# A change to a kernel

A Trainium2 kernel in raw Bass. Each change is traced through the code before it is run; then its result is given, and at the end why.

## The inputs

The reference program's inputs, by name, type and shape:

~~~text
x: float32 [2, 1024, 256]
ctx_1024: float32 [2, 77, 256]
mask_1x1xSxS2_bk1: bool [1, 1, 1024, 77]
L0_attn_attention_mask: int32 [4, 1024]
L0_attn_Wk: float32 [256, 256]
L0_attn_bk: float32 [256]
L0_attn_Wka: float32 [256, 256]
L0_attn_bka: float32 [256]
L0_attn_Wv: float32 [256, 256]
L0_attn_bv: float32 [256]
L0_attn_gamma: float32 [256]
L0_attn_beta: float32 [256]
L0_xattn_W_q: float32 [256, 256]
L0_xattn_W_k: float32 [256, 256]
L0_xattn_W_v: float32 [256, 256]
L0_xattn_W_o: float32 [256, 256]
L0_ffn_router_w: float32 [8, 256]
L0_ffn_router_b: float32 [8]
L0_ffn_w1: float32 [8, 1024, 256]
L0_ffn_b1: float32 [8, 1024]
L0_ffn_w2: float32 [8, 256, 1024]
L0_ffn_b2: float32 [8, 256]
L0_ffn_ln_w: float32 [256]
L0_ffn_ln_b: float32 [256]
~~~

## The kernel

This version passes the check below. Parts that the changes do not touch are left out, as marked.

~~~python
from contextlib import ExitStack
import concourse.bass as bass
from concourse import mybir
F32 = mybir.dt.float32
BF16 = mybir.dt.bfloat16
F16 = mybir.dt.float16
I32 = mybir.dt.int32
U32 = mybir.dt.uint32
U8 = mybir.dt.uint8
ALU = mybir.AluOpType
ACT = mybir.ActivationFunctionType
AX = mybir.AxisListType
P = 128
B, S, D = 2, 1024, 256
T = B * S
KD = D // P
TILES = T // P
CT = 4
CHUNK = CT * P
CPB = S // CHUNK
CHUNKS = T // CHUNK
SC = 77
HEADS, DK = 16, 16
HC = P // DK
HG = 4
VW = DK + 1
E, FF = 8, 1024
KF = FF // P
TOPK = 2
SLOT_TILES = TOPK * T // P + E - 1
XS_TILES = SLOT_TILES + 1
LOW = 2 ** 11
PAIRS = TOPK * TILES
EPS = 1e-5
EPS_FFN = 1e-12
MASKED = -1e30
QUADS = HEADS // 4
STEPS = CT * QUADS
RING = 4
CARRIES = 2 * CHUNKS + 1
GROUPS = TILES // CT
def decoder_layer(nc, x, ctxT, maskT, wk, bk, wka, bka, wv, bv, gamma, beta, wq, wxk, wxv, wo,
                  rw, rb, w1, b1, w2, b2, lnw, lnb, out):
    x2_dram = nc.dram_tensor("x2_rows", [T, D], F32).ap()
    sums = nc.dram_tensor("sums", [T + P, D], F32).ap()
    def tiles(rows):
        return rows.rearrange("(t p) d -> p t d", p=P)
    x_rows, out_rows, x2_rows, sum_rows = tiles(x), tiles(out), tiles(x2_dram), tiles(sums[0:T, :])
    with ExitStack() as ctx:
        def sb(name, shape, dt=F32):
            return ctx.enter_context(nc.sbuf_tensor(name, shape, dt))
        def sem(name):
            return ctx.enter_context(nc.semaphore(name))
        W1 = sb("expert_w1", [P, E * KD * FF])
        W2 = sb("expert_w2", [P, E * KF * D])
        LATE = sb("front_weights_then_b1", [P, E * FF])
        X2 = sb("x2", [P, TILES, D])
        R = sb("work", [P, 5888])
        w1_v = W1[:, :].rearrange("p (e k f) -> p e k f", e=E, k=KD)
        w2_v = W2[:, :].rearrange("p (e k n) -> p e k n", e=E, k=KF)
        EW = KD * FF
        EARLY = 5
        def slot(n):
            t, m = (W1, n) if n < 6 else (W2, n - 6)
            return t[:, EARLY * EW + m * 1024:EARLY * EW + (m + 1) * 1024]
        def by_tile(ap):
            return ap.rearrange("p (j d) -> p j d", j=CT)
        def by_chunk(ap):
            return ap.rearrange("p (k n) -> p k n", k=KD)
# ... lines 70 to 83 left out
        off = [0]
        def late(n):
            off[0] += n
            return LATE[:, off[0] - n:off[0]]
        def late_w():
            return late(KD * D).rearrange("p (k n) -> p k n", k=KD)
        wk_s, wka_s, wv_s, wq_s, wxk_s, wxv_s, wo_s = (late_w() for _ in range(7))
        B1_EARLY = 6 * KD * D // FF
# ... lines 92 to 96 left out
        assert off[0] <= E * FF
        b1_s = LATE[:, :].rearrange("p (e f) -> p e f", e=E)
# ... lines 99 to 103 left out
        xt = R[:, 0:256]
        xtT = R[:, 256:512].rearrange("p (k q) -> p k q", k=KD)
        hb = R[:, 512:1536]
        hg = R[:, 1536:2560]
        hgT = R[:, 2560:3584].rearrange("p (k q) -> p k q", k=KF)
        yt = R[:, 3584:3840]
        b2_s = R[:, 3840:5888].rearrange("p (e d) -> p e d", e=E)
        total = W1[:, 0:TILES * D].rearrange("p (t d) -> p t d", t=TILES)
        zed = W2[:, 6656:7680].rearrange("p (j d) -> p j d", j=CT)
        fin = W2[:, 2048:6144].rearrange("p (t d) -> p t d", t=TILES)
        lnw_s = W2[:, 6144:6144 + D]
        lnb_s = W2[:, 6400:6400 + D]
        ident = sb("identity", [P, P])
# ... lines 117 to 131 left out
        OUT_NORMS = LN1, LN3
# ... lines 133 to 142 left out
        token_of = sb("token_of_slot", [P, XS_TILES], U32)
        sum_of = sb("sum_of_slot", [P, XS_TILES], U32)
        weight_of = sb("weight_of_slot", [P, XS_TILES])
        load_rows = sb("load_rows", [P, 1], U32)
        add_rows = sb("add_rows", [P, 1], U32)
        expert_of = sb("expert_of_tile", [P, XS_TILES], I32)
# ... lines 149 to 190 left out
        pa = ctx.enter_context(nc.psum_tensor("psum_a", [P, KD, 512], F32))
        pb = ctx.enter_context(nc.psum_tensor("psum_b", [P, KD, 512], F32))
        pc = ctx.enter_context(nc.psum_tensor("psum_c", [P, KD, 512], F32))
        pv = ctx.enter_context(nc.psum_tensor("psum_v", [P, 512], F32))
        pm = ctx.enter_context(nc.psum_tensor("psum_m", [P, 512], F32))
        pb_t = pb[:, :, :].rearrange("p a (b d) -> p (a b) d", d=D)
        (consts_in, weights_in, ctx_in, experts_in, late_in, b2_in, ln_in, made, mask_made,
# ... lines 198 to 201 left out
         bka_ready, carry_zero) = (sem(n) for n in (
             "consts_in weights_in ctx_in experts_in late_in b2_in ln_in made mask_made "
# ... lines 204 to 208 left out
        (route_consts, route, ex_ready, count_mm, pos_ready, pos_mm, x2_out, load_set, add_set, table_ready, base_ready, yb_ready, neg_mean_ready, shift_ready, xt_in, xt_mm, xt_ready, h_mm,
         hb_ready, hg_ready, hgT_mm, hgT_ready, y_mm, y_ready, y_out, fin_step, fin_ready, fin_out,
         route_rows) = (
            sem(n) for n in (
                "route_consts route ex_ready count_mm pos_ready pos_mm x2_out load_set add_set table_ready base_ready yb_ready neg_mean_ready shift_ready xt_in xt_mm xt_ready h_mm "
                "hb_ready hg_ready hgT_mm hgT_ready y_mm y_ready y_out fin_step fin_ready fin_out "
                "route_rows").split())
        sum_in = [sem(f"sum_in{g}") for g in range(GROUPS)]
        block = ctx.enter_context(nc.Block())
        @block.sync
        def _(sp):
            sp.dma_start(xc, x_rows[:, 0:CT, :]).then_inc(x_in, 16)
            for dst, src in ((gam, gamma), (bet, beta), (bk_s, bk), (bka_s, bka), (bv_s, bv)):
                with nc.allow_non_contiguous_dma(reason="256 values, one per partition"):
                    sp.dma_start(dst[:, :], src.rearrange("(k p) -> p k", p=P)).then_inc(consts_in, 16)
            for dst, src in ((wk_s, wk), (wka_s, wka), (wv_s, wv)):
                sp.dma_start(dst, src.rearrange("(k p) n -> p k n", p=P)).then_inc(weights_in, 16)
            sp.dma_start(ctx_s, ctxT.rearrange("(k p) n -> p k n", p=P)).then_inc(ctx_in, 16)
            sp.dma_start(mask_raw, maskT).then_inc(ctx_in, 16)
            for dst, src in ((wxk_s, wxk), (wxv_s, wxv), (wq_s, wq), (wo_s, wo)):
                sp.dma_start(dst, src.rearrange("(k p) n -> p k n", p=P)).then_inc(ctx_in, 16)
            sp.dma_start(rw_s, rw.rearrange("(k p) e -> p k e", p=P)).then_inc(ctx_in, 16)
            sp.dma_start(rb_s, rb.partition_broadcast(P)).then_inc(ctx_in, 16)
            for e in range(EARLY):
                sp.dma_start(w1_v[:, e], w1[e].rearrange("(k p) f -> p k f", p=P)).then_inc(experts_in, 16)
                sp.dma_start(w2_v[:, e], w2[e].rearrange("(k p) d -> p k d", p=P)).then_inc(experts_in, 16)
            def load_chunk(n):
                sp.wait_ge(x_free, n)
                sp.dma_start(xc, x_rows[:, bass.ds(n * CT, CT), :]).then_inc(x_in, 16)
            def store_x2(it):
                sp.wait_ge(x2_kept, it + 1)
                for rows in (x2_rows, sum_rows):
                    sp.dma_start(rows[:, bass.ds(it * CT, CT), :], X2[:, bass.ds(it * CT, CT), :]).then_inc(x2_out, 16)
            load_chunk(1)
            with sp.Fori(1, CHUNKS - 1) as it:
                load_chunk(it + 1)
                store_x2(it - 1)
            sp.wait_ge(qT_ready, CHUNKS)
            for e in range(EARLY, E):
                sp.dma_start(w1_v[:, e], w1[e].rearrange("(k p) f -> p k f", p=P)).then_inc(experts_in, 16)
            sp.dma_start(b1_s[:, 0:B1_EARLY], b1[0:B1_EARLY].partition_broadcast(P)).then_inc(late_in, 16)
            store_x2(CHUNKS - 2)
            sp.dma_start(tiles(sums)[:, TILES, :], X2[:, 0, :]).then_inc(x2_out, 16)
            sp.wait_ge(lg_ready, CHUNKS)
            store_x2(CHUNKS - 1)
            for e in range(EARLY, E):
                sp.dma_start(w2_v[:, e], w2[e].rearrange("(k p) d -> p k d", p=P)).then_inc(experts_in, 16)
            sp.dma_start(b1_s[:, B1_EARLY:E], b1[B1_EARLY:E].partition_broadcast(P)).then_inc(late_in, 16)
            sp.wait_ge(xt_mm, 1)
            sp.dma_start(R[:, 3840:5888], b2.rearrange("e d -> (e d)").partition_broadcast(P)).then_inc(b2_in, 16)
            sp.wait_ge(y_ready, SLOT_TILES)
            sp.dma_start(lnw_s, lnw.partition_broadcast(P)).then_inc(ln_in, 16)
            sp.dma_start(lnb_s, lnb.partition_broadcast(P)).then_inc(ln_in, 16)
            sp.wait_ge(y_out, 16 * SLOT_TILES)
            for g in range(GROUPS):
                sp.dma_start(total[:, g * CT:(g + 1) * CT, :], sum_rows[:, g * CT:(g + 1) * CT, :]).then_inc(sum_in[g], 16)
            for g in range(GROUPS):
                sp.wait_ge(fin_ready, g + 1)
                sp.dma_start(out_rows[:, g * CT:(g + 1) * CT, :], fin[:, g * CT:(g + 1) * CT, :]).then_inc(fin_out, 16)
            sp.wait_ge(fin_out, 16 * GROUPS)
            sp.wait_ge(xt_in, 16 * XS_TILES)
        @block.gpsimd
        def _(pool):
            pool.memset(mhalf[:, :], -0.5).then_inc(made, 1)
            pool.memset(ident[:, :], 0.0).then_inc(made, 1)
            pool.memset(eye4[:, :, :], 0.0).then_inc(made, 1)
# ... lines 275 to 286 left out
            def rsqrt(norm, count):
                pool.wait_ge(norm["var_ready"], count)
                pool.tensor_tensor(norm["rstd"][:, :], norm["veps"][:, :], mhalf[:, :], ALU.pow).then_inc(norm["rstd_ready"], 1)
            def output(it):
                rsqrt(LN3, it + 1)
                pool.wait_ge(x2_ready, it + 1)
                pool.tensor_copy(X2[:, bass.ds(it * CT, CT), :], x2c).then_inc(x2_kept, 1)
# ... lines 294 to 320 left out
            pool.affine_select(out=tri, in_=ones_m, compare_op=ALU.is_gt, fill=0.0, base=0,
                               pattern=[[1, P]], channel_multiplier=-1).then_inc(route_consts, 1)
            def load_tile(idx):
                pool.indirect_dma_start(xt, None, x2_dram, bass.IndirectOffsetOnAxis(idx, 0)).then_inc(xt_in, 16)
            def add_tile(idx):
                pool.indirect_dma_start(sums, bass.IndirectOffsetOnAxis(idx, 0), yt, None,
                                        compute_op=ALU.add).then_inc(y_out, 16)
            pool.wait_ge(table_ready, TABLES)
            pool.wait_ge(x2_out, (2 * CHUNKS + 1) * 16)
            load_tile(token_of[:, 0:1])
            pool.wait_ge(xt_mm, 1)
            load_tile(token_of[:, 1:2])
            with pool.Fori(1, SLOT_TILES) as t:
                pool.wait_ge(xt_mm, t + 1)
                pool.tensor_copy(load_rows[:, :], token_of[:, bass.ds(t + 1, 1)]).then_inc(load_set, 1)
                pool.wait_ge(x2_out, (2 * CHUNKS + 1) * 16)
                pool.wait_ge(load_set, t)
                load_tile(load_rows[:, :])
                pool.wait_ge(y_ready, t)
                pool.tensor_copy(add_rows[:, :], sum_of[:, bass.ds(t - 1, 1)]).then_inc(add_set, 1)
                pool.wait_ge(x2_out, (2 * CHUNKS + 1) * 16)
                pool.wait_ge(add_set, t)
                add_tile(add_rows[:, :])
            pool.wait_ge(y_ready, SLOT_TILES)
            add_tile(sum_of[:, SLOT_TILES - 1:SLOT_TILES])
            pool.wait_ge(xt_in, 16 * XS_TILES)
            def base(g):
                pool.tensor_tensor(fin[:, g * CT:(g + 1) * CT, :], X2[:, g * CT:(g + 1) * CT, :],
                                   lnb_s.rearrange("p (j d) -> p j d", j=1).to_broadcast([P, CT, D]),
                                   ALU.add).then_inc(base_ready, 1)
            def last_scale(g):
                rsqrt(LN2, CHUNKS + g + 1)
                pool.wait_ge(LN2["rstd_ready"], CHUNKS + g + 1)
                pool.wait_ge(neg_mean_ready, g + 1)
                pool.tensor_tensor(shift[:, :], neg_mean[:, :], LN2["rstd"][:, :], ALU.mult).then_inc(shift_ready, 1)
            pool.wait_ge(ln_in, 2 * 16)
            for g in range(GROUPS):
                base(g)
# ... lines 359 to 363 left out
        def _(act):
# ... lines 365 to 367 left out
            def normalised(n):
                act.wait_ge(hT_mm, n + 1)
                for k in range(KD):
                    last = act.activation(hT[:, k, :], pb[:, k, :], ACT.Identity, scale=gam[:, k:k + 1],
                                          bias=bet[:, k:k + 1])
                last.then_inc(hT_ready, 1)
            def keys(n):
                act.wait_ge(k_mm, n + 1)
                for k in range(KD):
                    last = act.activation(keysT[:, k, :], pb[:, k, :], ACT.Identity, bias=bk_s[:, k:k + 1])
                last.then_inc(kT_ready, 1)
            def key_weights(n):
                act.wait_ge(ka_mm, n + 1)
                for k in range(KD):
                    last = act.activation(kexp[:, k, :], pb[:, k, :], ACT.Exp, scale=D ** -0.5, bias=bka_s[:, k:k + 1])
                last.then_inc(kexp_ready, 1)
            def x1_features(n):
                act.wait_ge(x1T_mm, n + 1)
                act.activation(x1T, pb[:, :, :], ACT.Copy).then_inc(x1T_ready, 1)
            def queries(n):
                act.wait_ge(q_mm, n + 1)
                act.activation(qT, pb[:, :, :], ACT.Copy).then_inc(qT_ready, 1)
            def output_features(it):
                act.wait_ge(x2T_mm, it + 1)
                act.activation(x2T, pb[:, :, :], ACT.Copy).then_inc(x2T_ready, 1)
            def cross_attention(it, nxt, prev):
                def turned_probs(h):
                    act.wait_ge(pT_mm, it * STEPS + h + 1)
                    act.activation(probT[0:SC, h % RING], pc[0:SC, h % 2, :].rearrange("p (h q) -> p h q", h=HG),
                                   ACT.Copy).then_inc(pT_ready, 1)
                def turned_heads(j):
                    act.wait_ge(mT_mm, it * CT + j + 1)
                    act.activation(mergedT[:, j % 2], pm[:, 0:D].rearrange("p (k q) -> p k q", k=KD),
                                   ACT.Copy).then_inc(mT_ready, 1)
# ... lines 402 to 429 left out
            output_features(CHUNKS - 1)
            act.wait_ge(route, ROUTE_DIFF)
            act.activation(ex, ex, ACT.Exp).then_inc(ex_ready, 1)
            def turned_rows(n):
                act.wait_ge(xt_mm, n)
                act.activation(xtT, pm[:, 0:D].rearrange("p (k q) -> p k q", k=KD), ACT.Copy).then_inc(xt_ready, 1)
            act.preload_act_table(ACT.Gelu)
            turned_rows(1)
            with act.Fori(0, SLOT_TILES) as t:
                for n in range(2):
                    act.wait_ge(hb_ready, t * 2 + n + 1)
                    act.activation(hg[:, n * 512:(n + 1) * 512], hb[:, n * 512:(n + 1) * 512],
                                   ACT.Gelu).then_inc(hg_ready, 1)
                turned_rows(t + 2)
                act.wait_ge(hgT_mm, t * 2 + 1)
                act.activation(hgT[:, 0:KF // 2, :], pb[:, 0, :].rearrange("p (k q) -> p k q", k=KF // 2),
                               ACT.Copy).then_inc(hgT_ready, 1)
            for g in range(GROUPS):
                act.wait_ge(shift_ready, g + 1)
                for j in range(CT):
                    last = act.activation(fin[:, g * CT + j, :], fin[:, g * CT + j, :], ACT.Identity,
# ... lines 451 to 453 left out
        def _(dve):
# ... lines 455 to 471 left out
            def normalise(norm, src, dst, count, done):
                dve.wait_ge(norm["rstd_ready"], count)
                for j in range(CT):
                    last = dve.tensor_scalar(dst[:, j, :], src[:, j, :], norm["mean"][:, j:j + 1], norm["rstd"][:, j:j + 1],
                                             ALU.subtract, ALU.mult)
                last.then_inc(done, 1)
# ... lines 478 to 496 left out
            def kept_in(n):
                return bass.ds(n + 1 + (n % CPB) * CHUNKS, 1)
            def input_moments(n):
                dve.wait_ge(x_in, n * 16 + 16)
                moments(LN1, xc, EPS, n + 1)
            def input_normalise(n):
                normalise(LN1, xc, h0, n + 1, h0_ready)
# ... lines 504 to 511 left out
            def invert(n, part):
                cols = slice(part % 2 * CHUNK // 2, (part % 2 + 1) * CHUNK // 2)
                dve.reciprocal(kw[:, part // 2, cols], csum[:, part // 2, cols]).then_inc(recip_ready, 1)
            def weigh_keys(n):
                dve.wait_ge(recip_ready, n * 4 + 4)
                dve.wait_ge(kk_ready, n + 1)
                dve.tensor_tensor(kw, kw, kexp, ALU.mult).then_inc(kw_ready, 1)
# ... lines 519 to 526 left out
            def times_values(n):
                dve.wait_ge(v_mm, n * KD + KD)
                for k in range(KD):
                    last = dve.scalar_tensor_tensor(attnT[:, k, :], pb[:, k, :], bv_s[:, k:k + 1], pooled[:, k, :],
                                                    ALU.add, ALU.mult)
                last.then_inc(attn_ready, 1)
            def x1_moments(n):
                dve.wait_ge(at_mm, n + 1)
                dve.tensor_tensor(h0, pb_t, xc, ALU.add).then_inc(x_free, 1)
                dve.wait_ge(x_free, n + 1)
                moments(LN2, h0, EPS, n + 1)
            def x1_normalise(n):
                normalise(LN2, h0, x1, n + 1, x1_ready)
            def output_moments(it):
                dve.wait_ge(r2_ready, it * CT + CT)
                moments(LN3, r2, EPS, it + 1)
            def output_normalise(it):
                normalise(LN3, r2, x2c, it + 1, x2_ready)
            def route_logits(it):
                dve.wait_ge(lg_mm, it + 1)
                dve.wait_ge(x2_kept, it + 1)
                dve.tensor_tensor(logits[:, bass.ds(it * CT, CT), :], pb[:, 0, 0:CT * E].rearrange("p (j e) -> p j e", j=CT),
                                  rb_s.rearrange("p (j e) -> p j e", j=1).to_broadcast([P, CT, E]),
                                  ALU.add).then_inc(lg_ready, 1)
            def cross_attention(it, nxt, prev):
                def residual(j):
                    dve.wait_ge(x1_kept, it + 1)
                    dve.wait_ge(o_mm, it * CT + j + 1)
                    dve.tensor_tensor(r2[:, j, :], pm[:, D:2 * D], X2[:, bass.ds(it * CT + j, 1), :].rearrange("p a d -> p (a d)"),
                                      ALU.add).then_inc(r2_ready, 1)
# ... lines 557 to 628 left out
            def then(ins):
                steps[0] += 1
                ins.then_inc(route, 1)
                dve.wait_ge(route, steps[0])
            def per_e(ap):
                return ap.rearrange("p (a e) -> p a e", a=1).to_broadcast([P, TILES, E])
            def per_t(ap):
                return ap.rearrange("p (t e) -> p t e", e=1).to_broadcast([P, TILES, E])
# ... lines 637 to 712 left out
            dve.tensor_copy(sum_of[:, :], empty).then_inc(table_ready, 1)
            dve.wait_ge(table_ready, TABLES)
            assert steps[0] == ROUTE_STEPS
            dve.wait_ge(late_in, 2 * 16)
            def hidden(t, e):
                for n in range(2):
                    dve.wait_ge(h_mm, t * 2 + n + 1)
                    dve.tensor_tensor(hb[:, n * 512:(n + 1) * 512], pa[:, n, :],
                                      b1_s[:, bass.ds(e, 1), n * 512:(n + 1) * 512].rearrange("p a f -> p (a f)"),
                                      ALU.add).then_inc(hb_ready, 1)
            def copy_hgT(t):
                dve.wait_ge(hgT_mm, t * 2 + 2)
                dve.tensor_copy(hgT[:, KF // 2:KF, :],
                                pb[:, 1, :].rearrange("p (k q) -> p k q", k=KF // 2)).then_inc(hgT_ready, 1)
            def finish_tile(n, e):
                dve.wait_ge(y_mm, n)
                dve.tensor_tensor(yt, pv[:, 0:D], b2_s[:, bass.ds(e, 1), :].rearrange("p a d -> p (a d)"),
                                  ALU.add).then_inc(yb_ready, 1)
                dve.wait_ge(yb_ready, n)
                dve.tensor_scalar(yt, yt, weight_of[:, bass.ds(n - 1, 1)], None, ALU.mult).then_inc(y_ready, 1)
            def expert(t):
                return nc.values_load(expert_of[0:1, bass.ds(t, 1)], engines=[mybir.EngineType.DVE], min_val=0, max_val=E - 1,
                                      skip_runtime_bounds_check_because="the table is clamped to the experts")
            hidden(0, expert(0))
            copy_hgT(0)
            dve.wait_ge(b2_in, 16)
            with dve.Fori(1, SLOT_TILES) as t:
                hidden(t, expert(t))
                finish_tile(t, expert(t - 1))
                copy_hgT(t)
                dve.wait_ge(y_out, t * 16)
            finish_tile(SLOT_TILES, expert(SLOT_TILES - 1))
            dve.wait_ge(ln_in, 2 * 16)
            def sum_moments(g):
                dve.wait_ge(sum_in[g], 16)
                moments(OUT_NORMS[g % 2], total[:, g * CT:(g + 1) * CT, :], EPS_FFN, CHUNKS + g // 2 + 1)
# ... lines 749 to 772 left out
        def _(pe):
# ... lines 774 to 785 left out
            def project(dst, w, src, halves=range(KD)):
                for c in halves:
                    for k in range(KD):
                        last = pe.matmul(dst[:, c, :], w[:, k, c * P:(c + 1) * P], src[:, k, :], start=(k == 0),
                                         stop=(k == KD - 1))
                return last
            def to_features(dst, src):
                for j in range(CT):
                    for k in range(KD):
                        last = pe.transpose(dst[:, k, j * P:(j + 1) * P], src[:, j, k * P:(k + 1) * P], ident[:, :])
                return last
            def normalised(n):
                pe.wait_ge(h0_ready, n + 1)
                to_features(pb, h0).then_inc(hT_mm, 1)
            def keys(n):
                pe.wait_ge(hT_ready, n + 1)
                project(pb, wk_s, hT).then_inc(k_mm, 1)
            def key_weights(n):
                pe.wait_ge(kT_ready, n + 1)
                project(pb, wka_s, keysT).then_inc(ka_mm, 1)
            def values(n, half, prev=None):
                if half == 0:
                    pe.wait_ge(kexp_ready, n + 1)
                    if prev is not None:
                        pe.wait_ge(lg_ready, prev + 1)
                project(pb, wv_s, hT, [half]).then_inc(v_mm, 1)
            def turn_attention(n):
                pe.wait_ge(attn_ready, n + 1)
                for j in range(CT):
                    for k in range(KD):
                        last = pe.transpose(pb_t[:, j, k * P:(k + 1) * P], attnT[:, k, j * P:(j + 1) * P], ident[:, :])
                last.then_inc(at_mm, 1)
            def x1_features(n):
                pe.wait_ge(x1_ready, n + 1)
                to_features(pb, x1).then_inc(x1T_mm, 1)
            def queries(n):
                pe.wait_ge(x1T_ready, n + 1)
                project(pb, wq_s, x1T).then_inc(q_mm, 1)
            def output_features(it):
                pe.wait_ge(x2_ready, it + 1)
                to_features(pb, x2c).then_inc(x2T_mm, 1)
            def route_logits(it):
                pe.wait_ge(x2T_ready, it + 1)
                for j in range(CT):
                    for k in range(KD):
                        last = pe.matmul(pb[:, 0, j * E:(j + 1) * E], x2T[:, k, j * P:(j + 1) * P], rw_s[:, k, :],
                                         start=(k == 0), stop=(k == KD - 1))
                last.then_inc(lg_mm, 1)
# ... lines 834 to 865 left out
                def turn_heads(j):
                    pe.wait_ge(merged_ready, it * CT + j + 1)
                    for k in range(KD):
                        last = pe.transpose(pm[:, k * P:(k + 1) * P], merged[:, j % 2, k * P:(k + 1) * P], ident[:, :])
                    last.then_inc(mT_mm, 1)
# ... lines 871 to 939 left out
            for i in range(PAIRS):
                pe.wait_ge(pos_ready, i + 1)
                pe.matmul(pc[:, 0, 0:3 * XS_TILES].rearrange("p (m t) -> p m t", m=3), at_pos[:, i % 4, :], marks[:, :, i, :], start=(i == 0),
                          stop=(i == PAIRS - 1)).then_inc(pos_mm, 1)
            def expert(t):
                return nc.values_load(expert_of[0:1, bass.ds(t, 1)], engines=[mybir.EngineType.PE], min_val=0, max_val=E - 1,
                                      skip_runtime_bounds_check_because="the table is clamped to the experts")
            def turn_rows(n):
                pe.wait_ge(xt_in, n * 16)
                for k in range(KD):
                    last = pe.transpose(pm[:, k * P:(k + 1) * P], xt[:, k * P:(k + 1) * P], ident[:, :])
                last.then_inc(xt_mm, 1)
            def up(t, e):
                pe.wait_ge(xt_ready, t + 1)
                for n in range(2):
                    for k in range(KD):
                        last = pe.matmul(pa[:, n, :], xtT[:, k, :],
                                         w1_v[:, bass.ds(e, 1), k, n * 512:(n + 1) * 512].rearrange("p a f -> p (a f)"),
                                         start=(k == 0), stop=(k == KD - 1))
                    last.then_inc(h_mm, 1)
            def down(n, e):
                pe.wait_ge(hgT_ready, n * 2)
                for k in range(KF):
                    last = pe.matmul(pv[:, 0:D], hgT[:, k, :], w2_v[:, bass.ds(e, 1), k, :].rearrange("p a d -> p (a d)"),
                                     start=(k == 0), stop=(k == KF - 1))
                last.then_inc(y_mm, 1)
            def turn_hidden(t):
                for n in range(2):
                    pe.wait_ge(hg_ready, t * 2 + n + 1)
                    for k in range(KF // 2):
                        q = n * (KF // 2) + k
                        last = pe.transpose(pb[:, n, k * P:(k + 1) * P], hg[:, q * P:(q + 1) * P], ident[:, :])
                    last.then_inc(hgT_mm, 1)
            pe.wait_ge(table_ready, 1)
            turn_rows(1)
            pe.wait_ge(experts_in, 2 * E * 16)
            up(0, expert(0))
            turn_rows(2)
            turn_hidden(0)
            with pe.Fori(1, SLOT_TILES) as t:
                up(t, expert(t))
                down(t, expert(t - 1))
                turn_rows(t + 2)
                turn_hidden(t)
            down(SLOT_TILES, expert(SLOT_TILES - 1))
MADE = 9
ROUTE_BOTH = 12
ROUTE_DIFF = 13
ROUTE_STEPS = ROUTE_DIFF + 14 + 2 * TOPK + 3 + 2 + 5 + 2 + 3
TABLES = 4
def kernel(**inputs):
# ... lines 991 to 993 left out
    def a(name, pre="L0_"):
        return np.asarray(inputs[pre + name])
    def turned(w, *axes):
        return np.ascontiguousarray(w.transpose(*axes)) if axes else np.ascontiguousarray(w.T)
    mask = a("mask_1x1xSxS2_bk1", "").reshape(S, SC)
    arrays = {
# ... lines 1000 to 1006 left out
        "w1": turned(a("ffn_w1"), 0, 2, 1), "b1": a("ffn_b1"), "w2": turned(a("ffn_w2"), 0, 2, 1), "b2": a("ffn_b2"),
# ... lines 1008 to 1010 left out
    args = {n: nc.dram_tensor(f"in_{n}", v.shape, mybir.dt.from_np(v.dtype), kind="ExternalInput").ap()
            for n, v in arrays.items()}
    result = nc.dram_tensor("out", (T, D), F32, kind="ExternalOutput").ap()
# ... lines 1014 to 1017 left out
~~~

## The check

Each version is built for the chip and then run in the instruction-level simulator with its race detector on. The run must end, and the outputs must be finite and agree with the reference within bounds. A version can fail by a data race, a semaphore race, a deadlock, NaN or inf, wrong values, a read of memory that it has not written, or a refusal by the build. The simulator fills memory that was never written with NaN and refuses most reads of bytes that still belong to an earlier tile.

## Change 1, to the kernel above

~~~diff
--- before.py
+++ after.py
@@ -39,8 +39,10 @@
 RING = 4
 CARRIES = 2 * CHUNKS + 1
 GROUPS = TILES // CT
+W1_ROW = KD * FF + KF
+RING3 = 3
 def decoder_layer(nc, x, ctxT, maskT, wk, bk, wka, bka, wv, bv, gamma, beta, wq, wxk, wxv, wo,
-                  rw, rb, w1, b1, w2, b2, lnw, lnb, out):
+                  rw, rb, w1b, w2, b2, lnw, lnb, out):
     x2_dram = nc.dram_tensor("x2_rows", [T, D], F32).ap()
     sums = nc.dram_tensor("sums", [T + P, D], F32).ap()
     def tiles(rows):
@@ -51,18 +53,14 @@
             return ctx.enter_context(nc.sbuf_tensor(name, shape, dt))
         def sem(name):
             return ctx.enter_context(nc.semaphore(name))
-        W1 = sb("expert_w1", [P, E * KD * FF])
+        FRONT = sb("front_then_w1_ring", [P, 12 * 1024])
         W2 = sb("expert_w2", [P, E * KF * D])
-        LATE = sb("front_weights_then_b1", [P, E * FF])
+        LATE = sb("front_weights_then_tail", [P, 6924])
         X2 = sb("x2", [P, TILES, D])
         R = sb("work", [P, 5888])
-        w1_v = W1[:, :].rearrange("p (e k f) -> p e k f", e=E, k=KD)
         w2_v = W2[:, :].rearrange("p (e k n) -> p e k n", e=E, k=KF)
-        EW = KD * FF
-        EARLY = 5
         def slot(n):
-            t, m = (W1, n) if n < 6 else (W2, n - 6)
-            return t[:, EARLY * EW + m * 1024:EARLY * EW + (m + 1) * 1024]
+            return FRONT[:, n * 1024:(n + 1) * 1024]
         def by_tile(ap):
             return ap.rearrange("p (j d) -> p j d", j=CT)
         def by_chunk(ap):
@@ -88,31 +86,33 @@
         def late_w():
             return late(KD * D).rearrange("p (k n) -> p k n", k=KD)
         wk_s, wka_s, wv_s, wq_s, wxk_s, wxv_s, wo_s = (late_w() for _ in range(7))
-        B1_EARLY = 6 * KD * D // FF
         kbd = late(B * HEADS * SC).rearrange("p (b c h k) -> p b c h k", b=B, c=KD, h=HC)
         vaug = late(B * HEADS * VW).rearrange("p (b h v) -> p b h v", b=B, h=HEADS)
         ctx_s = late(KD * B * SC).rearrange("p (k n) -> p k n", k=KD)
         rw_s = late(KD * E).rearrange("p (k e) -> p k e", k=KD)
         rb_s = late(E)
-        assert off[0] <= E * FF
-        b1_s = LATE[:, :].rearrange("p (e f) -> p e f", e=E)
+        assert off[0] <= 6924
+        b2_s = LATE[:, 0:E * D].rearrange("p (e d) -> p e d", e=E)
+        fin = LATE[:, 2048:6144].rearrange("p (t d) -> p t d", t=TILES)
+        lnw_s = LATE[:, 6144:6144 + D]
+        lnb_s = LATE[:, 6400:6400 + D]
         prob = R[:, 0:1232].rearrange("p (s h k) -> p s h k", s=RING, h=HG)
         probT = R[:, 1232:3280].rearrange("p (s h q) -> p s h q", s=RING, h=HG)
         merged = R[:, 3280:3792].rearrange("p (s d) -> p s d", s=2)
         mergedT = R[:, 3792:4304].rearrange("p (s k q) -> p s k q", s=2, k=KD)
         x2T = by_chunk(R[:, 4304:5328])
-        xt = R[:, 0:256]
-        xtT = R[:, 256:512].rearrange("p (k q) -> p k q", k=KD)
-        hb = R[:, 512:1536]
-        hg = R[:, 1536:2560]
-        hgT = R[:, 2560:3584].rearrange("p (k q) -> p k q", k=KF)
-        yt = R[:, 3584:3840]
-        b2_s = R[:, 3840:5888].rearrange("p (e d) -> p e d", e=E)
-        total = W1[:, 0:TILES * D].rearrange("p (t d) -> p t d", t=TILES)
-        zed = W2[:, 6656:7680].rearrange("p (j d) -> p j d", j=CT)
-        fin = W2[:, 2048:6144].rearrange("p (t d) -> p t d", t=TILES)
-        lnw_s = W2[:, 6144:6144 + D]
-        lnb_s = W2[:, 6400:6400 + D]
+        total = R[:, 0:TILES * D].rearrange("p (t d) -> p t d", t=TILES)
+        zed = R[:, 4096:5120].rearrange("p (j d) -> p j d", j=CT)
+        w1_ring = [FRONT[:, n * W1_ROW:(n + 1) * W1_ROW] for n in range(RING3)]
+        at_front = RING3 * W1_ROW
+        hidT = [FRONT[:, at_front + n * FF:at_front + (n + 1) * FF].rearrange("p (c q) -> p c q", c=KF) for n in range(2)]
+        at_front += 2 * FF
+        xt = [FRONT[:, at_front + n * D:at_front + (n + 1) * D] for n in range(2)]
+        at_front += 2 * D
+        xtT = [FRONT[:, at_front + n * D:at_front + (n + 1) * D].rearrange("p (k q) -> p k q", k=KD) for n in range(2)]
+        at_front += 2 * D
+        yt = [FRONT[:, at_front + n * D:at_front + (n + 1) * D] for n in range(2)]
+        assert at_front + 2 * D <= 12 * 1024
         ident = sb("identity", [P, P])
         mask_b = sb("mask_bias", [P, S], BF16)
         mask_raw = slot(11)[0:SC, 0:S // 4].bitcast(U8)
@@ -194,24 +194,24 @@
         pv = ctx.enter_context(nc.psum_tensor("psum_v", [P, 512], F32))
         pm = ctx.enter_context(nc.psum_tensor("psum_m", [P, 512], F32))
         pb_t = pb[:, :, :].rearrange("p a (b d) -> p (a b) d", d=D)
-        (consts_in, weights_in, ctx_in, experts_in, late_in, b2_in, ln_in, made, mask_made,
+        (consts_in, weights_in, ctx_in, w2_in, w1_in, b2_in, ln_in, made, mask_made,
          ctx_mm, kv_made, x_in, x_free, h0_ready, hT_mm, hT_ready, k_mm, kT_ready, ka_mm, kexp_ready, started, key_sum,
          kk_ready, recip_ready, kw_ready, pooled_ready, v_mm, attn_ready, at_mm, x1_ready, x1_kept, x1T_mm, x1T_ready,
          q_mm, qT_ready, s_mm, max_ready, sub_ready, exp_ready, pT_mm, pT_ready, pv_mm, rec_ready, scale_ready,
          merged_ready, mT_mm, mT_ready, o_mm, r2_ready, x2_ready, x2_kept, x2T_mm, x2T_ready, lg_mm, lg_ready,
          bka_ready, carry_zero) = (sem(n) for n in (
-             "consts_in weights_in ctx_in experts_in late_in b2_in ln_in made mask_made "
+             "consts_in weights_in ctx_in w2_in w1_in b2_in ln_in made mask_made "
              "ctx_mm kv_made x_in x_free h0_ready hT_mm hT_ready k_mm kT_ready ka_mm kexp_ready started key_sum "
              "kk_ready recip_ready kw_ready pooled_ready v_mm attn_ready at_mm x1_ready x1_kept x1T_mm x1T_ready "
              "q_mm qT_ready s_mm max_ready sub_ready exp_ready pT_mm pT_ready pv_mm rec_ready scale_ready "
              "merged_ready mT_mm mT_ready o_mm r2_ready x2_ready x2_kept x2T_mm x2T_ready lg_mm lg_ready "
              "bka_ready carry_zero").split())
-        (route_consts, route, ex_ready, count_mm, pos_ready, pos_mm, x2_out, load_set, add_set, table_ready, base_ready, yb_ready, neg_mean_ready, shift_ready, xt_in, xt_mm, xt_ready, h_mm,
-         hb_ready, hg_ready, hgT_mm, hgT_ready, y_mm, y_ready, y_out, fin_step, fin_ready, fin_out,
+        (route_consts, route, ex_ready, count_mm, pos_ready, pos_mm, x2_out, table_ready, base_ready, yb_ready, neg_mean_ready, shift_ready, xt_in, xt_mm, xt_ready, h_mm,
+         hT_made, y_mm, y_ready, y_out, fin_step, fin_ready, fin_out,
          route_rows) = (
             sem(n) for n in (
-                "route_consts route ex_ready count_mm pos_ready pos_mm x2_out load_set add_set table_ready base_ready yb_ready neg_mean_ready shift_ready xt_in xt_mm xt_ready h_mm "
-                "hb_ready hg_ready hgT_mm hgT_ready y_mm y_ready y_out fin_step fin_ready fin_out "
+                "route_consts route ex_ready count_mm pos_ready pos_mm x2_out table_ready base_ready yb_ready neg_mean_ready shift_ready xt_in xt_mm xt_ready h_mm "
+                "hT_made y_mm y_ready y_out fin_step fin_ready fin_out "
                 "route_rows").split())
         sum_in = [sem(f"sum_in{g}") for g in range(GROUPS)]
         block = ctx.enter_context(nc.Block())
@@ -229,9 +229,6 @@
                 sp.dma_start(dst, src.rearrange("(k p) n -> p k n", p=P)).then_inc(ctx_in, 16)
             sp.dma_start(rw_s, rw.rearrange("(k p) e -> p k e", p=P)).then_inc(ctx_in, 16)
             sp.dma_start(rb_s, rb.partition_broadcast(P)).then_inc(ctx_in, 16)
-            for e in range(EARLY):
-                sp.dma_start(w1_v[:, e], w1[e].rearrange("(k p) f -> p k f", p=P)).then_inc(experts_in, 16)
-                sp.dma_start(w2_v[:, e], w2[e].rearrange("(k p) d -> p k d", p=P)).then_inc(experts_in, 16)
             def load_chunk(n):
                 sp.wait_ge(x_free, n)
                 sp.dma_start(xc, x_rows[:, bass.ds(n * CT, CT), :]).then_inc(x_in, 16)
@@ -240,25 +237,25 @@
                 for rows in (x2_rows, sum_rows):
                     sp.dma_start(rows[:, bass.ds(it * CT, CT), :], X2[:, bass.ds(it * CT, CT), :]).then_inc(x2_out, 16)
             load_chunk(1)
+            for e in range(E):
+                sp.dma_start(w2_v[:, e], w2[e].rearrange("(k p) d -> p k d", p=P)).then_inc(w2_in, 16)
             with sp.Fori(1, CHUNKS - 1) as it:
                 load_chunk(it + 1)
                 store_x2(it - 1)
-            sp.wait_ge(qT_ready, CHUNKS)
-            for e in range(EARLY, E):
-                sp.dma_start(w1_v[:, e], w1[e].rearrange("(k p) f -> p k f", p=P)).then_inc(experts_in, 16)
-            sp.dma_start(b1_s[:, 0:B1_EARLY], b1[0:B1_EARLY].partition_broadcast(P)).then_inc(late_in, 16)
             store_x2(CHUNKS - 2)
             sp.dma_start(tiles(sums)[:, TILES, :], X2[:, 0, :]).then_inc(x2_out, 16)
             sp.wait_ge(lg_ready, CHUNKS)
             store_x2(CHUNKS - 1)
-            for e in range(EARLY, E):
-                sp.dma_start(w2_v[:, e], w2[e].rearrange("(k p) d -> p k d", p=P)).then_inc(experts_in, 16)
-            sp.dma_start(b1_s[:, B1_EARLY:E], b1[B1_EARLY:E].partition_broadcast(P)).then_inc(late_in, 16)
-            sp.wait_ge(xt_mm, 1)
-            sp.dma_start(R[:, 3840:5888], b2.rearrange("e d -> (e d)").partition_broadcast(P)).then_inc(b2_in, 16)
-            sp.wait_ge(y_ready, SLOT_TILES)
+            sp.dma_start(LATE[:, 0:E * D], b2.rearrange("e d -> (e d)").partition_broadcast(P)).then_inc(b2_in, 16)
             sp.dma_start(lnw_s, lnw.partition_broadcast(P)).then_inc(ln_in, 16)
             sp.dma_start(lnb_s, lnb.partition_broadcast(P)).then_inc(ln_in, 16)
+            sp.wait_ge(table_ready, 1)
+            for t in range(SLOT_TILES):
+                e = nc.values_load(expert_of[0:1, t:t + 1], engines=[mybir.EngineType.SP], min_val=0, max_val=E - 1,
+                                   skip_runtime_bounds_check_because="the table is clamped to the experts")
+                if t >= RING3:
+                    sp.wait_ge(hT_made, 2 * (t - RING3) + 2)
+                sp.dma_start(w1_ring[t % RING3], w1b[bass.ds(e, 1)].rearrange("a p f -> p (a f)")).then_inc(w1_in, 16)
             sp.wait_ge(y_out, 16 * SLOT_TILES)
             for g in range(GROUPS):
                 sp.dma_start(total[:, g * CT:(g + 1) * CT, :], sum_rows[:, g * CT:(g + 1) * CT, :]).then_inc(sum_in[g], 16)
@@ -266,7 +263,7 @@
                 sp.wait_ge(fin_ready, g + 1)
                 sp.dma_start(out_rows[:, g * CT:(g + 1) * CT, :], fin[:, g * CT:(g + 1) * CT, :]).then_inc(fin_out, 16)
             sp.wait_ge(fin_out, 16 * GROUPS)
-            sp.wait_ge(xt_in, 16 * XS_TILES)
+            sp.wait_ge(xt_in, 16 * SLOT_TILES)
         @block.gpsimd
         def _(pool):
             pool.memset(mhalf[:, :], -0.5).then_inc(made, 1)
@@ -320,42 +317,38 @@
             pool.wait_ge(route_consts, 6)
             pool.affine_select(out=tri, in_=ones_m, compare_op=ALU.is_gt, fill=0.0, base=0,
                                pattern=[[1, P]], channel_multiplier=-1).then_inc(route_consts, 1)
-            def load_tile(idx):
-                pool.indirect_dma_start(xt, None, x2_dram, bass.IndirectOffsetOnAxis(idx, 0)).then_inc(xt_in, 16)
-            def add_tile(idx):
-                pool.indirect_dma_start(sums, bass.IndirectOffsetOnAxis(idx, 0), yt, None,
+            def load_tile(t):
+                if t >= 2:
+                    pool.wait_ge(xt_mm, t - 1)
+                pool.indirect_dma_start(xt[t % 2], None, x2_dram,
+                                        bass.IndirectOffsetOnAxis(token_of[:, t:t + 1], 0)).then_inc(xt_in, 16)
+            def add_tile(t):
+                pool.wait_ge(y_ready, t + 1)
+                if t >= 1:
+                    pool.wait_ge(y_out, 16 * t)
+                pool.indirect_dma_start(sums, bass.IndirectOffsetOnAxis(sum_of[:, t:t + 1], 0), yt[t % 2], None,
                                         compute_op=ALU.add).then_inc(y_out, 16)
-            pool.wait_ge(table_ready, TABLES)
-            pool.wait_ge(x2_out, (2 * CHUNKS + 1) * 16)
-            load_tile(token_of[:, 0:1])
-            pool.wait_ge(xt_mm, 1)
-            load_tile(token_of[:, 1:2])
-            with pool.Fori(1, SLOT_TILES) as t:
-                pool.wait_ge(xt_mm, t + 1)
-                pool.tensor_copy(load_rows[:, :], token_of[:, bass.ds(t + 1, 1)]).then_inc(load_set, 1)
-                pool.wait_ge(x2_out, (2 * CHUNKS + 1) * 16)
-                pool.wait_ge(load_set, t)
-                load_tile(load_rows[:, :])
-                pool.wait_ge(y_ready, t)
-                pool.tensor_copy(add_rows[:, :], sum_of[:, bass.ds(t - 1, 1)]).then_inc(add_set, 1)
-                pool.wait_ge(x2_out, (2 * CHUNKS + 1) * 16)
-                pool.wait_ge(add_set, t)
-                add_tile(add_rows[:, :])
-            pool.wait_ge(y_ready, SLOT_TILES)
-            add_tile(sum_of[:, SLOT_TILES - 1:SLOT_TILES])
-            pool.wait_ge(xt_in, 16 * XS_TILES)
             def base(g):
                 pool.tensor_tensor(fin[:, g * CT:(g + 1) * CT, :], X2[:, g * CT:(g + 1) * CT, :],
                                    lnb_s.rearrange("p (j d) -> p j d", j=1).to_broadcast([P, CT, D]),
                                    ALU.add).then_inc(base_ready, 1)
+            pool.wait_ge(table_ready, TABLES)
+            pool.wait_ge(x2_out, (2 * CHUNKS + 1) * 16)
+            load_tile(0)
+            load_tile(1)
+            pool.wait_ge(ln_in, 2 * 16)
+            for t in range(SLOT_TILES):
+                if t + 2 < SLOT_TILES:
+                    load_tile(t + 2)
+                if t in (4, 8, 12, 16):
+                    base(t // 4 - 1)
+                add_tile(t)
             def last_scale(g):
                 rsqrt(LN2, CHUNKS + g + 1)
                 pool.wait_ge(LN2["rstd_ready"], CHUNKS + g + 1)
                 pool.wait_ge(neg_mean_ready, g + 1)
                 pool.tensor_tensor(shift[:, :], neg_mean[:, :], LN2["rstd"][:, :], ALU.mult).then_inc(shift_ready, 1)
-            pool.wait_ge(ln_in, 2 * 16)
             for g in range(GROUPS):
-                base(g)
                 rsqrt(OUT_NORMS[g % 2], CHUNKS + g // 2 + 1)
                 if g >= 1:
                     last_scale(g - 1)
@@ -430,20 +423,27 @@
             output_features(CHUNKS - 1)
             act.wait_ge(route, ROUTE_DIFF)
             act.activation(ex, ex, ACT.Exp).then_inc(ex_ready, 1)
-            def turned_rows(n):
-                act.wait_ge(xt_mm, n)
-                act.activation(xtT, pm[:, 0:D].rearrange("p (k q) -> p k q", k=KD), ACT.Copy).then_inc(xt_ready, 1)
+            def turned_rows(t):
+                act.wait_ge(xt_mm, t + 1)
+                act.activation(xtT[t % 2], pm[:, 0:D].rearrange("p (k q) -> p k q", k=KD), ACT.Copy).then_inc(xt_ready, 1)
+            def hidden(t):
+                src = (pa, pb)[t % 2]
+                bias = w1_ring[t % RING3][:, KD * FF:W1_ROW]
+                if t >= 2:
+                    act.wait_ge(y_mm, t - 1)
+                for n in range(2):
+                    act.wait_ge(h_mm, 2 * t + n + 1)
+                    for c in range(n * KF // 2, (n + 1) * KF // 2):
+                        q = c - n * KF // 2
+                        last = act.activation(hidT[t % 2][:, c, :], src[:, n, q * P:(q + 1) * P], ACT.Gelu,
+                                              bias=bias[:, c:c + 1])
+                    last.then_inc(hT_made, 1)
             act.preload_act_table(ACT.Gelu)
-            turned_rows(1)
-            with act.Fori(0, SLOT_TILES) as t:
-                for n in range(2):
-                    act.wait_ge(hb_ready, t * 2 + n + 1)
-                    act.activation(hg[:, n * 512:(n + 1) * 512], hb[:, n * 512:(n + 1) * 512],
-                                   ACT.Gelu).then_inc(hg_ready, 1)
-                turned_rows(t + 2)
-                act.wait_ge(hgT_mm, t * 2 + 1)
-                act.activation(hgT[:, 0:KF // 2, :], pb[:, 0, :].rearrange("p (k q) -> p k q", k=KF // 2),
-                               ACT.Copy).then_inc(hgT_ready, 1)
+            turned_rows(0)
+            for t in range(SLOT_TILES):
+                hidden(t)
+                if t + 1 < SLOT_TILES:
+                    turned_rows(t + 1)
             for g in range(GROUPS):
                 act.wait_ge(shift_ready, g + 1)
                 for j in range(CT):
@@ -713,35 +713,17 @@
             dve.tensor_copy(sum_of[:, :], empty).then_inc(table_ready, 1)
             dve.wait_ge(table_ready, TABLES)
             assert steps[0] == ROUTE_STEPS
-            dve.wait_ge(late_in, 2 * 16)
-            def hidden(t, e):
-                for n in range(2):
-                    dve.wait_ge(h_mm, t * 2 + n + 1)
-                    dve.tensor_tensor(hb[:, n * 512:(n + 1) * 512], pa[:, n, :],
-                                      b1_s[:, bass.ds(e, 1), n * 512:(n + 1) * 512].rearrange("p a f -> p (a f)"),
-                                      ALU.add).then_inc(hb_ready, 1)
-            def copy_hgT(t):
-                dve.wait_ge(hgT_mm, t * 2 + 2)
-                dve.tensor_copy(hgT[:, KF // 2:KF, :],
-                                pb[:, 1, :].rearrange("p (k q) -> p k q", k=KF // 2)).then_inc(hgT_ready, 1)
-            def finish_tile(n, e):
-                dve.wait_ge(y_mm, n)
-                dve.tensor_tensor(yt, pv[:, 0:D], b2_s[:, bass.ds(e, 1), :].rearrange("p a d -> p (a d)"),
+            dve.wait_ge(b2_in, 16)
+            for t in range(SLOT_TILES):
+                e = nc.values_load(expert_of[0:1, t:t + 1], engines=[mybir.EngineType.DVE], min_val=0, max_val=E - 1,
+                                   skip_runtime_bounds_check_because="the table is clamped to the experts")
+                if t >= 2:
+                    dve.wait_ge(y_out, 16 * (t - 1))
+                dve.wait_ge(y_mm, t + 1)
+                dve.tensor_tensor(yt[t % 2], pv[:, 0:D], b2_s[:, bass.ds(e, 1), :].rearrange("p a d -> p (a d)"),
                                   ALU.add).then_inc(yb_ready, 1)
-                dve.wait_ge(yb_ready, n)
-                dve.tensor_scalar(yt, yt, weight_of[:, bass.ds(n - 1, 1)], None, ALU.mult).then_inc(y_ready, 1)
-            def expert(t):
-                return nc.values_load(expert_of[0:1, bass.ds(t, 1)], engines=[mybir.EngineType.DVE], min_val=0, max_val=E - 1,
-                                      skip_runtime_bounds_check_because="the table is clamped to the experts")
-            hidden(0, expert(0))
-            copy_hgT(0)
-            dve.wait_ge(b2_in, 16)
-            with dve.Fori(1, SLOT_TILES) as t:
-                hidden(t, expert(t))
-                finish_tile(t, expert(t - 1))
-                copy_hgT(t)
-                dve.wait_ge(y_out, t * 16)
-            finish_tile(SLOT_TILES, expert(SLOT_TILES - 1))
+                dve.wait_ge(yb_ready, t + 1)
+                dve.tensor_scalar(yt[t % 2], yt[t % 2], weight_of[:, t:t + 1], None, ALU.mult).then_inc(y_ready, 1)
             dve.wait_ge(ln_in, 2 * 16)
             def sum_moments(g):
                 dve.wait_ge(sum_in[g], 16)
@@ -941,47 +923,46 @@
                 pe.wait_ge(pos_ready, i + 1)
                 pe.matmul(pc[:, 0, 0:3 * XS_TILES].rearrange("p (m t) -> p m t", m=3), at_pos[:, i % 4, :], marks[:, :, i, :], start=(i == 0),
                           stop=(i == PAIRS - 1)).then_inc(pos_mm, 1)
-            def expert(t):
-                return nc.values_load(expert_of[0:1, bass.ds(t, 1)], engines=[mybir.EngineType.PE], min_val=0, max_val=E - 1,
-                                      skip_runtime_bounds_check_because="the table is clamped to the experts")
-            def turn_rows(n):
-                pe.wait_ge(xt_in, n * 16)
+            def turn_rows(t):
+                pe.wait_ge(xt_in, (t + 1) * 16)
                 for k in range(KD):
-                    last = pe.transpose(pm[:, k * P:(k + 1) * P], xt[:, k * P:(k + 1) * P], ident[:, :])
+                    last = pe.transpose(pm[:, k * P:(k + 1) * P], xt[t % 2][:, k * P:(k + 1) * P], ident[:, :])
                 last.then_inc(xt_mm, 1)
-            def up(t, e):
+            def up(t):
+                dst = (pa, pb)[t % 2]
+                w1 = w1_ring[t % RING3][:, 0:KD * FF].rearrange("p (k f) -> p k f", k=KD)
+                pe.wait_ge(w1_in, (t + 1) * 16)
                 pe.wait_ge(xt_ready, t + 1)
                 for n in range(2):
-                    for k in range(KD):
-                        last = pe.matmul(pa[:, n, :], xtT[:, k, :],
-                                         w1_v[:, bass.ds(e, 1), k, n * 512:(n + 1) * 512].rearrange("p a f -> p (a f)"),
-                                         start=(k == 0), stop=(k == KD - 1))
+                    if t >= 2:
+                        pe.wait_ge(hT_made, 2 * (t - 2) + n + 1)
+                    for q in range(KF // 2):
+                        c = n * KF // 2 + q
+                        for k in range(KD):
+                            last = pe.matmul(dst[:, n, q * P:(q + 1) * P], w1[:, k, c * P:(c + 1) * P], xtT[t % 2][:, k, :],
+                                             start=(k == 0), stop=(k == KD - 1))
                     last.then_inc(h_mm, 1)
-            def down(n, e):
-                pe.wait_ge(hgT_ready, n * 2)
-                for k in range(KF):
-                    last = pe.matmul(pv[:, 0:D], hgT[:, k, :], w2_v[:, bass.ds(e, 1), k, :].rearrange("p a d -> p (a d)"),
-                                     start=(k == 0), stop=(k == KF - 1))
+            def down(t):
+                e = nc.values_load(expert_of[0:1, t:t + 1], engines=[mybir.EngineType.PE], min_val=0, max_val=E - 1,
+                                   skip_runtime_bounds_check_because="the table is clamped to the experts")
+                if t >= 1:
+                    pe.wait_ge(yb_ready, t)
+                for c in range(KF):
+                    if c % (KF // 2) == 0:
+                        pe.wait_ge(hT_made, 2 * t + c // (KF // 2) + 1)
+                    last = pe.matmul(pv[:, 0:D], hidT[t % 2][:, c, :], w2_v[:, bass.ds(e, 1), c, :].rearrange("p a d -> p (a d)"),
+                                     start=(c == 0), stop=(c == KF - 1))
                 last.then_inc(y_mm, 1)
-            def turn_hidden(t):
-                for n in range(2):
-                    pe.wait_ge(hg_ready, t * 2 + n + 1)
-                    for k in range(KF // 2):
-                        q = n * (KF // 2) + k
-                        last = pe.transpose(pb[:, n, k * P:(k + 1) * P], hg[:, q * P:(q + 1) * P], ident[:, :])
-                    last.then_inc(hgT_mm, 1)
             pe.wait_ge(table_ready, 1)
-            turn_rows(1)
-            pe.wait_ge(experts_in, 2 * E * 16)
-            up(0, expert(0))
-            turn_rows(2)
-            turn_hidden(0)
-            with pe.Fori(1, SLOT_TILES) as t:
-                up(t, expert(t))
-                down(t, expert(t - 1))
-                turn_rows(t + 2)
-                turn_hidden(t)
-            down(SLOT_TILES, expert(SLOT_TILES - 1))
+            pe.wait_ge(w2_in, E * 16)
+            turn_rows(0)
+            for t in range(SLOT_TILES):
+                up(t)
+                if t + 1 < SLOT_TILES:
+                    turn_rows(t + 1)
+                if t >= 1:
+                    down(t - 1)
+            down(SLOT_TILES - 1)
 MADE = 9
 ROUTE_BOTH = 12
 ROUTE_DIFF = 13
@@ -996,6 +977,9 @@
     def turned(w, *axes):
         return np.ascontiguousarray(w.transpose(*axes)) if axes else np.ascontiguousarray(w.T)
     mask = a("mask_1x1xSxS2_bk1", "").reshape(S, SC)
+    w1_rows = turned(a("ffn_w1").reshape(E, FF, KD, P), 0, 3, 2, 1).reshape(E, P, KD * FF)
+    b1_cols = turned(a("ffn_b1").reshape(E, KF, P), 0, 2, 1)
+    w1b = np.ascontiguousarray(np.concatenate([w1_rows, b1_cols], axis=2))
     arrays = {
         "x": np.ascontiguousarray(a("x", "").reshape(T, D)),
         "ctxT": turned(a("ctx_1024", "").reshape(B * SC, D)),
@@ -1004,7 +988,7 @@
         "wv": turned(a("attn_Wv")), "bv": a("attn_bv"), "gamma": a("attn_gamma"), "beta": a("attn_beta"),
         "wq": turned(a("xattn_W_q")), "wxk": turned(a("xattn_W_k")), "wxv": turned(a("xattn_W_v")), "wo": turned(a("xattn_W_o")),
         "rw": turned(a("ffn_router_w")), "rb": a("ffn_router_b"),
-        "w1": turned(a("ffn_w1"), 0, 2, 1), "b1": a("ffn_b1"), "w2": turned(a("ffn_w2"), 0, 2, 1), "b2": a("ffn_b2"),
+        "w1b": w1b, "w2": turned(a("ffn_w2"), 0, 2, 1), "b2": a("ffn_b2"),
         "lnw": a("ffn_ln_w"), "lnb": a("ffn_ln_b"),
     }
     nc = bacc.Bacc("TRN2", target_bir_lowering=False, num_devices=1)
~~~

### Trace

1. Hunks in order.
 - Constants `W1_ROW` = 2*1024+8 = 2056 and `RING3` = 3; arguments `w1`, `b1` become `w1b`.
 - SBUF: `FRONT` (12288 words) replaces `W1`; `LATE` shrinks to 6924 words; `slot(n)` lies wholly in `FRONT`.
 - Views: `b2_s`, `fin`, `lnw_s`, `lnb_s` move to `LATE`; `total`, `zed` to `R`; `w1_ring`, `hidT`, `xt`, `xtT`, `yt` to `FRONT`.
 - Semaphores: `w2_in`, `w1_in`, `hT_made` arrive; `experts_in`, `late_in`, `load_set`, `add_set`, `hb_ready`, `hg_ready`, `hgT_mm`, `hgT_ready` go.
 - SP: all of `w2` early, b2 and norms after `lg_ready`, then 39 ring loads.
 - Pool: unrolled loads into two `xt` buffers, adds from two `yt` buffers, `base` inside the loop.
 - ACT: Gelu from PSUM (`pa` or `pb`) with bias into `hidT`. DVE: only the finishing of each tile. PE: `up` produces transposed hidden rows, so the hidden transposes vanish.
 - Host: `w1b` is formed.

2. Sizes. SLOT_TILES = 2*2048/128+7 = 39. In `FRONT` the ring takes 0..6168, `hidT` to 8216, `xt` to 8728, `xtT` to 9240, `yt` to 9752; the assertion against 12288 holds. `LATE`: seven weights 3584, kbd 2464 (6048), vaug 544 (6592), ctx 308 (6900), rw 16, rb 8 give 6924. Total SBUF shrinks, because 16384 words of `W1` become 12288 and `LATE` falls from 8192.

3. Does the late data in `LATE` overwrite live front weights? b2 covers words 0..2048 (wk, wka, wv, wq), and the norm weights cover 6144..6656. Their DMAs follow `sp.wait_ge(lg_ready, CHUNKS)` on SP. The last `lg_ready` follows the last `lg_mm`, which follows the last x2 features and hence the final attention products. `fin` (2048..6144) is written by `base` after `pool.wait_ge(ln_in, 2 * 16)`, a full count. rw and rb at 6900 stay clear. Closed by the `lg_ready` wait.

4. Does the ring overwrite live slots of `FRONT`? The ring loads stand after that same wait and `sp.wait_ge(table_ready, 1)`. x2c was copied out before `x2_kept`, which `store_x2(CHUNKS - 1)` awaits. The slot assignments themselves are left out and are not guessed at. The old code loaded `w1` and `w2` rows over the slots after `qT_ready` and `lg_ready`, so no printed line puts routing data there.

5. Host layout. `w1_rows` gives [E, P, KD, FF] from [E, FF, KD, P] by axes 0,3,2,1, and `b1_cols[e, p, c]` is b1[e, c*128+p]. `up` forms for chunk c the stationary `w1[:, k, c*P:(c+1)*P]` against `xtT[:, k, :]`, so partitions are hidden features and the per-partition bias column c fits. In `down`, `hidT[:, c, :]` is [feature, row], the right stationary operand. Values agree.

6. PSUM. `dst[:, n, q*P:(q+1)*P]` puts four sequential groups in one bank. Each group finishes both k before the next `start`, so clearing the bank's bits loses nothing; the Trainium skill (PSUM) says only data accumulated by a still open group is at risk. Reuse: `up(2)` half 0 waits `hT_made` 1, half 1 waits 2; `up(20)` half 0 waits 37, which is `hidden(18)` half 0. ACT therefore finished that bank. `pv`: `down(t)` waits `yb_ready` t, after DVE read tile t-1. `pm`: `turn_rows(t+1)` follows `up(t)`, which waited `xt_ready` t+1, so ACT had read `pm`. All closed.

7. Buffer reuse. `hidden(2)` waits `y_mm` 1, so `down(0)` has read `hidT[0]`. `load_tile(2)` waits `xt_mm` 1, so the transposes of tile 0 are complete. `turned_rows(2)` waits `xt_mm` 3, issued on PE after `up(1)` and so after `up(0)`; MATMULs complete in program order. DVE at t=2 waits `y_out` 16, add 0, before writing `yt[0]`. Ring load 3 waits `hT_made` 2, after both the weights and bias of row 0 were consumed. The write-after-read side is sound.

8. Progress. At t=0 Pool issues load 2 after `xt_mm` 1, then add 0 needs `y_ready` 1, so `down(0)`, which PE reaches after `up(1)` and `turn_rows(2)`. Tile 2 was loaded before add 0, and ring row 1 needs no wait. At t=38 `down(37)` and the final `down(38)` follow; `turn_rows(39)` is absent, and SP's final count is correspondingly 16*39. No cycle appears.

9. Now the read side of the DMA semaphores. Question: does `pe.wait_ge(xt_in, (t + 1) * 16)` identify load t? Pool issues `load_tile(0)` and `load_tile(1)` with nothing between them; the wait in `load_tile` exists only for t >= 2. Both increment `xt_in` by 16. At `turn_rows(0)` the wait is for 16 while up to 32 increments are pending. Ten from load 0 and six from load 1 meet it, with part of `xt[0]` unwritten. The Trainium skill (DMA) states exactly this: with two DMAs in flight on one semaphore, the wait can pass before the earlier has landed, because engines finish independently. The removed code had `pool.wait_ge(xt_mm, 1)` between the first two loads, and each later load waited for `xt_mm` of the one before, so only one was in flight.

10. Does a later trip restore order? `load_tile(2)` waits `xt_mm` 1, which says only that load 0 was consumed; load 1 may still be pending, and PE's wait for 32 can be met by increments of loads 1 and 2 mixed. Nothing closes it for loads 0, 1 and 2.

11. The same question for `w1_in`. For t = 0, 1, 2 SP issues three ring loads with no wait (`if t >= RING3`), each `.then_inc(w1_in, 16)`, and PE waits 16 in `up(0)`. Issue from one SP queue gives no completion order: the skill says completion is not FIFO per issuing engine. Three loads can contribute to a count of 16. This is a second instance. By contrast `w2_in`, `ln_in` and `x2_out` are waited at their totals, `sum_in` has one semaphore per group, and `y_out` has each add waiting for the previous one.

12. Other checks. `base` reads `X2` and `lnb_s` in SBUF on Pool, legal. ACT reads PSUM and writes SBUF, legal. `expert_of` on SP is read after `table_ready` 1, as on PE.

13. Weighing. The shared in-flight counts on `xt_in` and `w1_in` hold on every schedule as ambiguous waits; stale reads would follow only on some. The ambiguous semaphore wait is therefore the expected first report, at PE's first waits on the loads. No build refusal, deadlock or value error was found. Forecast: a semaphore race.

Verdict before the run: it fails with a semaphore race (chance of passing: 8 in 100).

### Result

The version failed with a semaphore race.

~~~text
SemaphoreRace: PE (I-4631) waits for semaphore $181 xt_in >= 16, which can be met by Pool (I-583) (incremented it to 16) and also by Pool (I-586) (incremented it to 32): on hardware the wait may pass after either.
~~~

## Trying a fix

Steps 9 to 11 found it: PE's first wait, `xt_in >= 16` on $181, can be met by Pool I-583 (to 16) or I-586 (to 32), the unordered loads 0 and 1. Each buffer needs its own semaphore; `w1_in` has the same slip across three ring rows.

~~~diff
--- before.py
+++ after.py
@@ -195,5 +195,5 @@
         pm = ctx.enter_context(nc.psum_tensor("psum_m", [P, 512], F32))
         pb_t = pb[:, :, :].rearrange("p a (b d) -> p (a b) d", d=D)
-        (consts_in, weights_in, ctx_in, w2_in, w1_in, b2_in, ln_in, made, mask_made,
+        (consts_in, weights_in, ctx_in, w2_in, b2_in, ln_in, made, mask_made,
          ctx_mm, kv_made, x_in, x_free, h0_ready, hT_mm, hT_ready, k_mm, kT_ready, ka_mm, kexp_ready, started, key_sum,
          kk_ready, recip_ready, kw_ready, pooled_ready, v_mm, attn_ready, at_mm, x1_ready, x1_kept, x1T_mm, x1T_ready,
@@ -201,5 +201,5 @@
          merged_ready, mT_mm, mT_ready, o_mm, r2_ready, x2_ready, x2_kept, x2T_mm, x2T_ready, lg_mm, lg_ready,
          bka_ready, carry_zero) = (sem(n) for n in (
-             "consts_in weights_in ctx_in w2_in w1_in b2_in ln_in made mask_made "
+             "consts_in weights_in ctx_in w2_in b2_in ln_in made mask_made "
              "ctx_mm kv_made x_in x_free h0_ready hT_mm hT_ready k_mm kT_ready ka_mm kexp_ready started key_sum "
              "kk_ready recip_ready kw_ready pooled_ready v_mm attn_ready at_mm x1_ready x1_kept x1T_mm x1T_ready "
@@ -207,12 +207,14 @@
              "merged_ready mT_mm mT_ready o_mm r2_ready x2_ready x2_kept x2T_mm x2T_ready lg_mm lg_ready "
              "bka_ready carry_zero").split())
-        (route_consts, route, ex_ready, count_mm, pos_ready, pos_mm, x2_out, table_ready, base_ready, yb_ready, neg_mean_ready, shift_ready, xt_in, xt_mm, xt_ready, h_mm,
+        (route_consts, route, ex_ready, count_mm, pos_ready, pos_mm, x2_out, table_ready, base_ready, yb_ready, neg_mean_ready, shift_ready, xt_mm, xt_ready, h_mm,
          hT_made, y_mm, y_ready, y_out, fin_step, fin_ready, fin_out,
          route_rows) = (
             sem(n) for n in (
-                "route_consts route ex_ready count_mm pos_ready pos_mm x2_out table_ready base_ready yb_ready neg_mean_ready shift_ready xt_in xt_mm xt_ready h_mm "
+                "route_consts route ex_ready count_mm pos_ready pos_mm x2_out table_ready base_ready yb_ready neg_mean_ready shift_ready xt_mm xt_ready h_mm "
                 "hT_made y_mm y_ready y_out fin_step fin_ready fin_out "
                 "route_rows").split())
         sum_in = [sem(f"sum_in{g}") for g in range(GROUPS)]
+        xt_in = [sem(f"xt_in{n}") for n in range(2)]
+        w1_in = [sem(f"w1_in{n}") for n in range(RING3)]
         block = ctx.enter_context(nc.Block())
         @block.sync
@@ -256,5 +258,5 @@
                 if t >= RING3:
                     sp.wait_ge(hT_made, 2 * (t - RING3) + 2)
-                sp.dma_start(w1_ring[t % RING3], w1b[bass.ds(e, 1)].rearrange("a p f -> p (a f)")).then_inc(w1_in, 16)
+                sp.dma_start(w1_ring[t % RING3], w1b[bass.ds(e, 1)].rearrange("a p f -> p (a f)")).then_inc(w1_in[t % RING3], 16)
             sp.wait_ge(y_out, 16 * SLOT_TILES)
             for g in range(GROUPS):
@@ -264,5 +266,6 @@
                 sp.dma_start(out_rows[:, g * CT:(g + 1) * CT, :], fin[:, g * CT:(g + 1) * CT, :]).then_inc(fin_out, 16)
             sp.wait_ge(fin_out, 16 * GROUPS)
-            sp.wait_ge(xt_in, 16 * SLOT_TILES)
+            for n in range(2):
+                sp.wait_ge(xt_in[n], 16 * ((SLOT_TILES + 1 - n) // 2))
         @block.gpsimd
         def _(pool):
@@ -322,5 +325,5 @@
                     pool.wait_ge(xt_mm, t - 1)
                 pool.indirect_dma_start(xt[t % 2], None, x2_dram,
-                                        bass.IndirectOffsetOnAxis(token_of[:, t:t + 1], 0)).then_inc(xt_in, 16)
+                                        bass.IndirectOffsetOnAxis(token_of[:, t:t + 1], 0)).then_inc(xt_in[t % 2], 16)
             def add_tile(t):
                 pool.wait_ge(y_ready, t + 1)
@@ -925,5 +928,5 @@
                           stop=(i == PAIRS - 1)).then_inc(pos_mm, 1)
             def turn_rows(t):
-                pe.wait_ge(xt_in, (t + 1) * 16)
+                pe.wait_ge(xt_in[t % 2], (t // 2 + 1) * 16)
                 for k in range(KD):
                     last = pe.transpose(pm[:, k * P:(k + 1) * P], xt[t % 2][:, k * P:(k + 1) * P], ident[:, :])
@@ -932,5 +935,5 @@
                 dst = (pa, pb)[t % 2]
                 w1 = w1_ring[t % RING3][:, 0:KD * FF].rearrange("p (k f) -> p k f", k=KD)
-                pe.wait_ge(w1_in, (t + 1) * 16)
+                pe.wait_ge(w1_in[t % RING3], (t // RING3 + 1) * 16)
                 pe.wait_ge(xt_ready, t + 1)
                 for n in range(2):
~~~

Load t+2 waits for `xt_mm` t+1, after PE's wait for load t; ring load t+3 waits for `hT_made` 2t+2, after PE's wait for row t. So each semaphore has one load in flight. SP's final counts are 20*16 and 19*16 for 39 tiles. Three extra semaphores still leave fewer than the passing kernel had. The main risk is a second fault in the left-out lines, hidden by the early stop; a pass is likely. Chance of passing: 82 in 100.

The patched version passed the check.

The run confirms that no wait in the patched version is met ambiguously in the simulator; it was not run on a chip. The patch cures the fault and adds no wait inside the loops: two row loads and three ring rows may still be in flight, so no overlap is given up. The `xt_in` and `w1_in` halves were tried together, and neither was tested alone. No other printed place needs the same repair.

## Why change 1 failed

The rule comes from the Trainium skill's DMA page: a DMA's engines finish independently, so two DMAs in flight on one semaphore can fill a count early. An increment that a wait did not count is safe if it is ordered after that wait, or after the increments that the wait counted; those of load 1 are ordered after neither.

Before the change, the `xt_mm` waits kept one row load outstanding, and `experts_in` was awaited at its total.

A chip could give wrong values: PE could transpose `xt[0]` before load 0 has wholly landed. The page reports stale partitions on trn2 from this pattern; this kernel was not run there.

The trace in hindsight. The forecast before the first run was right, and step 9 decided it. Recounted numbers agree: 39 tiles, `FRONT` to 9752, `LATE` 6924, `hT_made` 37 for `up(20)`.

Step 11's second fault, three ring loads on `w1_in`, is not in the message; the patched version splits that semaphore too, so it lacks the fault. Step 4 rested partly on slot assignments, of which only that of `mask_raw` is printed, in the diff; the patched version keeps that layout and passes, which settles it for the simulator only.

To carry over. When a change lets several DMAs be in flight on one semaphore, as a ring of buffers does, check for each wait below the total whether an increment that it does not count is ordered neither after the wait nor after the increments that it counts.
